# LayerNorm, single-head attention and complex tensor-train feed-forward with residual

A Trainium2 kernel in raw Bass for eight cores, and a series of changes to it. Each change is traced through the code, then its result is given.

Each core handles one batch of 4096 rows. In the prologue the vector, scalar and gpsimd engines normalise 32 row tiles, which DMA transposes place in `XT`, while the tensor engine transposes W3, folds W3 and W4 into `W34`, and b3 and W4 into `cb`, through the `fold` list of 18 blocks over four PSUM banks (`obank`), and forms `A` from W1 and W2. The value tiles go to `V`, and the complex weights are expanded from their factors into `Wf`. The main loop takes 32 query tiles: scores go through four ring banks, the vector engine finds the row maximum, the scalar engine takes exponentials, DMA transposes them into `ET`, and the tensor engine accumulates values in `po` and the feed-forward products in `pf`. Each engine runs its own program, and explicit semaphores with counted waits are all that order one engine against another.

## The reference

~~~python
import numpy as np
import jax
import jax.numpy as jnp
def _softmax(x, axis=-1):
    return jax.nn.softmax(x, axis=axis)
def _gelu(x):
    return jax.nn.gelu(x, approximate=True)
def _silu(x):
    return jax.nn.silu(x)
def _sigmoid(x):
    return jax.nn.sigmoid(x)
def _layernorm(x, axis=-1, eps=1e-5):
    m = jnp.mean(x, axis=axis, keepdims=True)
    v = jnp.var(x, axis=axis, keepdims=True)
    return (x - m) / jnp.sqrt(v + eps)
def _scatter_add(tgt, idx, src, axis=0):
    return tgt.at[idx].add(src)
def _segment_sum(src, seg, n):
    return jax.ops.segment_sum(src, seg, n)
kernel_name = 'mk_prb_d1_jaxref_1024_ab427d'
def setup_inputs(seed: int = 0):
    np.random.seed(seed)
    _w = jnp.asarray
    def _L0_attn_setup():
        import jax, jax.numpy as jnp
        import numpy as np
        import math
        D_MODEL = 1024
        EMB = 1024
        key = jax.random.key(seed)
        ks = jax.random.split(key, 9)
        s = 1.0 / math.sqrt(EMB)
        x = jax.random.normal(ks[0], (4, 2048, EMB), dtype=jnp.float32)
        W1 = jax.random.uniform(ks[1], (EMB, EMB), minval=-s, maxval=s)
        b1 = jax.random.uniform(ks[2], (EMB,), minval=-s, maxval=s)
        W2 = jax.random.uniform(ks[3], (EMB, EMB), minval=-s, maxval=s)
        b2 = jax.random.uniform(ks[4], (EMB,), minval=-s, maxval=s)
        W3 = jax.random.uniform(ks[5], (EMB, EMB), minval=-s, maxval=s)
        b3 = jax.random.uniform(ks[6], (EMB,), minval=-s, maxval=s)
        W4 = jax.random.uniform(ks[7], (EMB, EMB), minval=-s, maxval=s)
        b4 = jax.random.uniform(ks[8], (EMB,), minval=-s, maxval=s)
        return {'x': x, 'W1': W1, 'b1': b1, 'W2': W2, 'b2': b2, 'W3': W3, 'b3': b3, 'W4': W4, 'b4': b4}
    _L0_attn_in = _L0_attn_setup()
    def _L0_ffn_setup():
        import jax, jax.numpy as jnp
        import numpy as np
        OUT_FEATURES = 512
        IN_FEATURES = 512
        def _unfold_tt(G1, G2):
            W = jnp.einsum('abcd,cefg->abefdg', G1, G2)
            return W.reshape(OUT_FEATURES, IN_FEATURES)
        key = jax.random.key(seed)
        ks = jax.random.split(key, 5)
        std = np.sqrt(2.0 / IN_FEATURES).astype(np.float32)
        x = jax.random.normal(ks[0], (8, 4096, 2 * IN_FEATURES), dtype=jnp.float32)
        G1_R = jax.random.uniform(ks[1], (1, 32, 4, 32), jnp.float32, -std, std)
        G2_R = jax.random.uniform(ks[2], (4, 16, 1, 16), jnp.float32, -std, std)
        G1_I = jax.random.uniform(ks[3], (1, 32, 4, 32), jnp.float32, -std, std)
        G2_I = jax.random.uniform(ks[4], (4, 16, 1, 16), jnp.float32, -std, std)
        bias_real = jnp.zeros((OUT_FEATURES,), jnp.float32)
        bias_imag = jnp.zeros((OUT_FEATURES,), jnp.float32)
        return {'x': x, 'G1_R': G1_R, 'G2_R': G2_R, 'G1_I': G1_I, 'G2_I': G2_I, 'bias_real': bias_real, 'bias_imag': bias_imag}
    _L0_ffn_in = _L0_ffn_setup()
    _d = {
        "L0_attn_x": _L0_attn_in["x"],
        "L0_attn_W1": _L0_attn_in["W1"],
        "L0_attn_b1": _L0_attn_in["b1"],
        "L0_attn_W2": _L0_attn_in["W2"],
        "L0_attn_b2": _L0_attn_in["b2"],
        "L0_attn_W3": _L0_attn_in["W3"],
        "L0_attn_b3": _L0_attn_in["b3"],
        "L0_attn_W4": _L0_attn_in["W4"],
        "L0_attn_b4": _L0_attn_in["b4"],
        "L0_ffn_G1_R": _L0_ffn_in["G1_R"],
        "L0_ffn_G2_R": _L0_ffn_in["G2_R"],
        "L0_ffn_G1_I": _L0_ffn_in["G1_I"],
        "L0_ffn_G2_I": _L0_ffn_in["G2_I"],
        "L0_ffn_bias_real": _L0_ffn_in["bias_real"],
        "L0_ffn_bias_imag": _L0_ffn_in["bias_imag"],
    }
    _x0 = _d["L0_attn_x"]
    _d["L0_attn_x"] = jax.random.normal(jax.random.fold_in(jax.random.key(seed), 1), (8, 4096, 1024), dtype=_x0.dtype)
    del _x0
    return _d
def reference(L0_attn_x, L0_attn_W1, L0_attn_b1, L0_attn_W2, L0_attn_b2, L0_attn_W3, L0_attn_b3, L0_attn_W4, L0_attn_b4, L0_ffn_G1_R, L0_ffn_G2_R, L0_ffn_G1_I, L0_ffn_G2_I, L0_ffn_bias_real, L0_ffn_bias_imag):
    def _L0_attn_ref(x, W1, b1, W2, b2, W3, b3, W4, b4):
        import jax, jax.numpy as jnp
        import numpy as np
        import math
        D_MODEL = 1024
        EMB = 1024
        Q = x @ W1 + b1
        K = x @ W2 + b2
        V = x @ W3 + b3
        scale = 1.0 / math.sqrt(D_MODEL)
        scores = jnp.einsum('bse,bte->bst', Q, K) * scale
        attn = jax.nn.softmax(scores, axis=-1)
        out = jnp.einsum('bst,bte->bse', attn, V)
        return out @ W4 + b4
    def _L0_ffn_ref(x, G1_R, G2_R, G1_I, G2_I, bias_real, bias_imag):
        import jax, jax.numpy as jnp
        import numpy as np
        OUT_FEATURES = 512
        IN_FEATURES = 512
        def _unfold_tt(G1, G2):
            W = jnp.einsum('abcd,cefg->abefdg', G1, G2)
            return W.reshape(OUT_FEATURES, IN_FEATURES)
        W_real = _unfold_tt(G1_R, G2_R)
        W_imag = _unfold_tt(G1_I, G2_I)
        x_real, x_imag = jnp.split(x, 2, axis=-1)
        out_real = x_real @ W_real.T - x_imag @ W_imag.T + bias_real
        out_imag = x_real @ W_imag.T + x_imag @ W_real.T + bias_imag
        return jnp.concatenate([out_real, out_imag], axis=-1)
    x = L0_attn_x
    xn = _layernorm(x, axis=-1)
    x = x + _L0_attn_ref(xn, L0_attn_W1, L0_attn_b1, L0_attn_W2, L0_attn_b2, L0_attn_W3, L0_attn_b3, L0_attn_W4, L0_attn_b4) + _L0_ffn_ref(xn, L0_ffn_G1_R, L0_ffn_G2_R, L0_ffn_G1_I, L0_ffn_G2_I, L0_ffn_bias_real, L0_ffn_bias_imag)
    return x
~~~

## The kernel

This version passes the check below.

~~~python
import numpy as np
import concourse.bass as bass
import concourse.mybir as mybir
from concourse.bass_utils import run_bass_kernel_spmd
from contextlib import ExitStack
F32 = mybir.dt.float32
BF16 = mybir.dt.bfloat16
AF = mybir.ActivationFunctionType
ALU = mybir.AluOpType
AX = mybir.AxisListType
D = 1024
NCORES = 8
SCALE = 0.03125
T = 4096
NT = T // 128
NTB = T // 512
NGRP = NT // 4
AFOLD = 16
def build_nc():
    nc = bass.Bass("TRN2", target_bir_lowering=False,
                   dynamic_dma_scratch_size=8192)
    x_d = nc.dram_tensor("x", [T, D], F32, kind="ExternalInput").ap()
    w1_d = nc.dram_tensor("W1", [D, D], F32, kind="ExternalInput").ap()
    b1_d = nc.dram_tensor("b1", [D], F32, kind="ExternalInput").ap()
    w2_d = nc.dram_tensor("W2", [D, D], F32, kind="ExternalInput").ap()
    b2_d = nc.dram_tensor("b2", [D], F32, kind="ExternalInput").ap()
    w3_d = nc.dram_tensor("W3", [D, D], F32, kind="ExternalInput").ap()
    b3_d = nc.dram_tensor("b3", [D], F32, kind="ExternalInput").ap()
    w4_d = nc.dram_tensor("W4", [D, D], F32, kind="ExternalInput").ap()
    b4_d = nc.dram_tensor("b4", [D], F32, kind="ExternalInput").ap()
    g1r_d = nc.dram_tensor("G1R", [1, 32, 4, 32], F32, kind="ExternalInput").ap()
    g2r_d = nc.dram_tensor("G2R", [4, 16, 1, 16], F32, kind="ExternalInput").ap()
    g1i_d = nc.dram_tensor("G1I", [1, 32, 4, 32], F32, kind="ExternalInput").ap()
    g2i_d = nc.dram_tensor("G2I", [4, 16, 1, 16], F32, kind="ExternalInput").ap()
    br_d = nc.dram_tensor("brl", [512], F32, kind="ExternalInput").ap()
    bi_d = nc.dram_tensor("bim", [512], F32, kind="ExternalInput").ap()
    out_d = nc.dram_tensor("out", [T, D], F32, kind="ExternalOutput").ap()
    es = ExitStack()
    E = es.enter_context
    XT = E(nc.sbuf_tensor("XT", [128, 8, T], BF16))
    V = E(nc.sbuf_tensor("V", [128, NT, D], BF16))
    A = E(nc.sbuf_tensor("A", [128, 8, D], BF16))
    Wf = E(nc.sbuf_tensor("Wf", [128, 4, 1536], BF16))
    S = E(nc.sbuf_tensor("S", [128, 2048], F32))
    Et = E(nc.sbuf_tensor("Et", [128, 4096], BF16))
    ET = E(nc.sbuf_tensor("ET", [128, 2, 32, 128], BF16))
    GT = E(nc.sbuf_tensor("GT", [128, 8, 512], BF16))
    xr = E(nc.sbuf_tensor("xr", [128, 2, D], F32))
    cb = E(nc.sbuf_tensor("cb", [128, D], F32))
    ub = E(nc.sbuf_tensor("ub", [128, D], F32))
    XS = E(nc.sbuf_tensor("XS", [128, 4, 128], BF16))
    junk = E(nc.sbuf_tensor("junk", [128, D], BF16))
    b1c = E(nc.sbuf_tensor("b1c", [128, 8], BF16))
    cc = E(nc.sbuf_tensor("cc", [128, 9], F32))
    su = E(nc.sbuf_tensor("su", [128, 1], F32))
    nsc = E(nc.sbuf_tensor("nsc", [128, 1], F32))
    rstd = E(nc.sbuf_tensor("rstd", [128, NT], F32))
    nmr = E(nc.sbuf_tensor("nmr", [128, NT], F32))
    c2 = E(nc.sbuf_tensor("c2", [128, NT], F32))
    mx8 = E(nc.sbuf_tensor("mx8", [128, 8], F32))
    mxv = E(nc.sbuf_tensor("mxv", [128, 1], F32))
    mxr = E(nc.sbuf_tensor("mxr", [128, 1], F32))
    rraw = E(nc.sbuf_tensor("rraw", [128, 1], F32))
    rrow = E(nc.sbuf_tensor("rrow", [128, 1], F32))
    ngm = E(nc.sbuf_tensor("ngm", [128, 1], F32))
    r8 = E(nc.sbuf_tensor("r8", [128, 2, 2], F32))
    rsm = E(nc.sbuf_tensor("rsm", [128, 1], F32))
    rrv = E(nc.sbuf_tensor("rrv", [128, 1], F32))
    xg = [S[:, 0:1024], S[:, 1024:2048], xr[:, 0, :], Et[:, 2048:4096].bitcast(F32)]
    b4_in = xr[:, 1, :]
    bias_in = GT[:, 0:4, :].rearrange("p a n -> p (a n)").bitcast(F32)
    W3raw = V[:, 8:16, :]
    W4raw = V[:, 16:24, :]
    W2raw = V[:, 24:32, :]
    W2T = V[:, 16:24, :]
    W1raw = A
    W1T = V[:, 24:32, :]
    W3T = XT[:, :, 3072:4096]
    W4half = [W4raw[:, :, 0:512], W4raw[:, :, 512:1024]]
    W34 = ET[:, :, :, :].rearrange("p a b c -> p (a b c)").rearrange("p (k n) -> p k n", k=8)
    ident = XS[:, 0, :]
    bn6 = XS[:, 1, 0:96].bitcast(F32).rearrange("p (s n) -> p s n", s=4)
    bn2 = XS[:, 1, 96:112].bitcast(F32).rearrange("p (s n) -> p s n", s=4)
    vep = XS[:, 1, 112:120].bitcast(F32).unsqueeze(2)
    sd1 = XS[:, 1, 120:128].bitcast(F32).unsqueeze(2)
    xnn = [Et[:, 0:1024], Et[:, 1024:2048]]
    aflat = A[:, :, :].rearrange("p a n -> p (a n)").bitcast(F32)
    g1e = [aflat[:, 512 * ri:512 * (ri + 1)].rearrange("p (q d g) -> p q d g", q=4, d=8)
           for ri in range(2)]
    g2e = [aflat[0:64, 1024 + 128 * ri:1152 + 128 * ri].rearrange("p (d g) -> p d g", d=8)
           for ri in range(2)]
    g1x = [Wf[:, :, 1024 + 256 * ri:1280 + 256 * ri].bitcast(F32)
           .rearrange("p q (b c) -> p q b c", b=32) for ri in range(2)]
    g2x = [junk[:, 128 * ri:128 * (ri + 1)].bitcast(F32).rearrange("p (c e) -> p c e", c=4)
           for ri in range(2)]
    identF = aflat[:, 2432:2560]
    g1n = [aflat[:, 2560 + 32 * ri:2592 + 32 * ri] for ri in range(2)]
    g2n = [aflat[0:64, 2624 + 16 * ri:2640 + 16 * ri] for ri in range(2)]
    bn8 = aflat[0:24, 2656:2784]
    gtf = GT[:, :, :].rearrange("p a n -> p (a n)").bitcast(F32)
    wacc, wtmp = [gtf[:, 1024 * v:1024 * (v + 1)]
                  .rearrange("p (q b e) -> p q b e", q=2, b=32) for v in range(2)]
    rep = ub[:, :].bitcast(BF16).rearrange("p (s j n) -> p s j n", s=2, j=8)
    b2rep = rep[:, 0]
    b3rep = rep[:, 1]
    ring = E(nc.psum_tensor("ring", [128, 2048], F32))
    po = E(nc.psum_tensor("po", [128, 1024], F32))
    pf = E(nc.psum_tensor("pf", [128, 1024], F32))
    bank = [ring[:, 512 * b:512 * (b + 1)] for b in range(4)]
    pt = [bank[b].bitcast(BF16).rearrange("p (j n) -> p j n", j=8) for b in range(2)]
    big = [po, pf]
    obank = [po[:, 0:512], po[:, 512:1024], pf[:, 0:512], pf[:, 512:1024]]
    fold = ([(0, 0), (1, 0), (8, 0), (2, 0), (3, 0), (8, 1)] + [(m, 1) for m in range(4)]
            + [(m, h) for m in range(4, 8) for h in range(2)])
    gps = [bank[2], bank[3]]
    g2ps = [pf[:, 512:576], pf[:, 576:640]]
    bps = pf[:, 640:664]
    def sem(name):
        return E(nc.semaphore(name))
    s_gtp, s_w3tp, s_w34m = sem("gtp"), sem("w3tp"), sem("w34m")
    s_vmm = sem("vmm")
    s_cm, s_am, s_ubm = sem("cm"), sem("am"), sem("ubm")
    s_gmm, s_smm, s_pv, s_pvl = sem("gmm"), sem("smm"), sem("pv"), sem("pvl")
    s_k1, s_k2, s_k3 = sem("k1"), sem("k2"), sem("k3")
    s_pt = [sem("pt0"), sem("pt1")]
    s_idf, s_g1e, s_rep, s_cbe = sem("idf"), sem("g1e"), sem("rep"), sem("cbe")
    s_wdv = sem("wdv")
    s_bns, s_bna, s_vep, s_nmr = sem("bns"), sem("bna"), sem("vep"), sem("nmr")
    s_c, s_ub, s_su, s_c2 = sem("c"), sem("ub"), sem("su"), sem("c2")
    s_smx, s_mxc, s_rraw, s_rrow = sem("smx"), sem("mxc"), sem("rraw"), sem("rrow")
    s_mxr, s_ngm, s_rs = sem("mxr"), sem("ngm"), sem("rs")
    s_add1, s_add2, s_add3 = sem("add1"), sem("add2"), sem("add3")
    s_rr, s_cmb = sem("rr"), sem("cmb")
    s_g2e, s_g1x, s_g2x = sem("g2e"), sem("g1x"), sem("g2x")
    s_ln, s_rstd, s_w34e = sem("ln"), sem("rstd"), sem("w34e")
    s_vev, s_ae, s_gev, s_scp, s_exp = sem("vev"), sem("ae"), sem("gev"), sem("scp"), sem("exp")
    s_id, s_nsc, s_lnap, s_wsum, s_cba = sem("id"), sem("nsc"), sem("lnap"), sem("wsum"), sem("cba")
    s_xs = sem("xs")
    d_g, d_bb, d_bc = sem("d_g"), sem("d_bb"), sem("d_bc")
    d_w2, d_w1 = sem("d_w2"), sem("d_w1")
    d_w4 = [sem("d_w4a"), sem("d_w4b")]
    d_w3 = [sem(f"d_w3{k}") for k in range(4)]
    d_xg = [sem(f"d_xg{k}") for k in range(4)]
    d_xt = [sem("d_xt0"), sem("d_xt1")]
    d_w2t, d_w1t = sem("d_w2t"), sem("d_w1t")
    d_xr = [sem("d_xr0"), sem("d_xr1")]
    d_t = [sem("d_t0"), sem("d_t1")]
    d_out = [sem("d_out0"), sem("d_out1")]
    def rows(k):
        return slice(k * 128, (k + 1) * 128)
    def sync_program(e):
        for ri, (g1, g2) in enumerate(((g1r_d, g2r_d), (g1i_d, g2i_d))):
            e.dma_start(g1n[ri], bass.AP(g1.tensor, 0, [[32, 128], [1, 32]])).then_inc(d_g, 16)
            e.dma_start(g2n[ri], bass.AP(g2.tensor, 0, [[16, 64], [1, 16]])).then_inc(d_g, 16)
        for s, b_d in enumerate((b1_d, b2_d, b3_d)):
            e.dma_start(bn8[8 * s:8 * s + 8, :], bass.AP(b_d.tensor, 0, [[128, 8], [1, 128]])
                        ).then_inc(d_bc, 16)
        e.wait_ge(d_w3[2], 16)
        for k in range(4):
            e.dma_start(xg[k], x_d[rows(k), :]).then_inc(d_xg[k], 16)
        for k in range(NT):
            e.wait_ge(s_lnap, k + 1)
            e.dma_start_transpose(XT[:, :, rows(k)], xnn[k % 2]).then_inc(d_xt[k % 2], 16)
            if k + 4 < NT:
                e.dma_start(xg[k % 4], x_d[rows(k + 4), :]).then_inc(d_xg[k % 4], 16)
            if 4 <= k < 12:
                if k == 4:
                    e.wait_ge(d_w2, 64)
                    e.wait_ge(s_w34e, 18)
                e.dma_start_transpose(W2T[:, :, rows(k - 4)], W2raw[:, k - 4, :]
                                      ).then_inc(d_w2t, 16)
            elif 13 <= k < 17:
                if k == 13:
                    e.wait_ge(d_w1, 64)
                    e.wait_ge(d_w2t, 128)
                for m in (2 * (k - 13), 2 * (k - 13) + 1):
                    e.dma_start_transpose(W1T[:, :, rows(m)], W1raw[:, m, :]
                                          ).then_inc(d_w1t, 16)
        e.dma_start(b4_in, bass.AP(b4_d.tensor, 0, [[0, 128], [1, 1024]])).then_inc(d_bb, 16)
        e.wait_ge(s_wdv, 28)
        e.dma_start(bias_in[:, 0:512], bass.AP(br_d.tensor, 0, [[0, 128], [1, 512]])
                    ).then_inc(d_bb, 16)
        e.dma_start(bias_in[:, 512:1024], bass.AP(bi_d.tensor, 0, [[0, 128], [1, 512]])
                    ).then_inc(d_bb, 16)
        e.wait_ge(s_lnap, NT)
        e.dma_start(xr[:, 0, :], x_d[rows(0), :]).then_inc(d_xr[0], 16)
        e.wait_ge(s_cbe, 2)
        e.dma_start(xr[:, 1, :], x_d[rows(1), :]).then_inc(d_xr[1], 16)
        for i in range(NT):
            if i == 0:
                e.wait_ge(s_vmm, NT)
            elif i >= 2:
                e.wait_ge(s_pv, i - 1)
            for h in (1, 0):
                e.wait_ge(s_exp, 2 * i + 2 - h)
                e.dma_start_transpose(
                    ET[:, i % 2, 16 * h:16 * h + 16, :],
                    Et[:, 2048 * h:2048 * (h + 1)]).then_inc(d_t[h], 16)
            if i >= 1:
                o = i - 1
                e.wait_ge(s_cmb, o + 1)
                e.dma_start(out_d[rows(o), :], xr[:, o % 2, :]).then_inc(d_out[o % 2], 16)
                if i + 1 < NT:
                    e.wait_ge(d_out[o % 2], 16 * (o // 2 + 1))
                    e.dma_start(xr[:, o % 2, :], x_d[rows(i + 1), :]
                                ).then_inc(d_xr[o % 2], 16)
        o = NT - 1
        for h in range(2):
            e.wait_ge(s_cmb, NT + h)
            e.dma_start(out_d[rows(o), h * 512:(h + 1) * 512],
                        xr[:, o % 2, h * 512:(h + 1) * 512]).then_inc(d_out[o % 2], 16)
        e.wait_ge(d_out[0], 16 * (NT // 2))
        e.wait_ge(d_out[1], 16 * (NT // 2 + 1))
    def gpsimd_program(e):
        e.memset(ident[:, :], 0.0).then_inc(s_id, 1)
        e.wait_ge(s_id, 1)
        e.affine_select(out=ident[:, :], in_=ident[:, :],
                        compare_op=ALU.not_equal, fill=1.0, base=0,
                        pattern=[[-1, 128]], channel_multiplier=1).then_inc(s_id, 1)
        def load_w4(h):
            e.dma_start(W4half[h], w4_d[:, 512 * h:512 * (h + 1)]
                        .rearrange("(c p) n -> p c n", p=128)).then_inc(d_w4[h], 16)
        def load_pair(dst, src, k, done):
            e.dma_start(dst[:, 2 * k:2 * k + 2, :],
                        src[256 * k:256 * (k + 1), :]
                        .rearrange("(c p) n -> p c n", p=128)).then_inc(done, 16)
        load_w4(0)
        load_pair(W3raw, w3_d, 0, d_w3[0])
        load_pair(W3raw, w3_d, 1, d_w3[1])
        load_w4(1)
        load_pair(W3raw, w3_d, 2, d_w3[2])
        load_pair(W3raw, w3_d, 3, d_w3[3])
        load_pair(W2raw, w2_d, 0, d_w2)
        load_pair(W2raw, w2_d, 1, d_w2)
        e.memset(nsc[:, :], -SCALE).then_inc(s_nsc, 1)
        def ln_apply(k):
            e.wait_ge(s_nmr, k + 1)
            if k >= 2:
                e.wait_ge(d_xt[k % 2], 16 * (k // 2))
            e.tensor_scalar(xnn[k % 2], xg[k % 4], rstd[:, k:k + 1], nmr[:, k:k + 1],
                            ALU.mult, ALU.add).then_inc(s_lnap, 1)
        for k in range(NT):
            ln_apply(k)
            if k in (1, 3):
                load_pair(W2raw, w2_d, 2 + k // 2, d_w2)
            elif k in (5, 7, 9, 11):
                if k == 5:
                    e.wait_ge(s_gtp, 3)
                load_pair(W1raw, w1_d, (k - 5) // 2, d_w1)
        e.wait_ge(s_wdv, 28)
        e.tensor_tensor(Wf[:, :, 1024:1536], Wf[:, :, 0:512], Wf[:, :, 512:1024],
                        ALU.add).then_inc(s_wsum, 1)
        e.wait_ge(s_wsum, 1)
        e.tensor_tensor(Wf[:, :, 512:1024], Wf[:, :, 512:1024], Wf[:, :, 0:512],
                        ALU.subtract).then_inc(s_wsum, 1)
        e.wait_ge(s_cbe, 2)
        for i in range(NT):
            if i == 0:
                e.wait_ge(d_xt[0], 16 * (NT // 2))
                e.wait_ge(d_xt[1], 16 * (NT // 2))
            else:
                e.wait_ge(s_k1, i)
            e.tensor_tensor(XS[:, :, :], XT[:, 0:4, rows(i)], XT[:, 4:8, rows(i)],
                            ALU.add).then_inc(s_xs, 1)
            e.wait_ge(s_rraw, i + 1)
            e.tensor_tensor(xr[:, i % 2, :], xr[:, i % 2, :], cb[:, :],
                            ALU.add).then_inc(s_cba, 1)
    def vector_program(e):
        def stats(k):
            s = k % 4
            e.wait_ge(d_xg[k % 4], 16 * (k // 4 + 1))
            e.bn_stats(bn6[:, s, 0:6], xg[k % 4][:, 0:512]).then_inc(s_bns, 1)
            e.bn_stats(bn6[:, s, 6:12], xg[k % 4][:, 512:1024]).then_inc(s_bns, 1)
            e.wait_ge(s_bns, 2 * k + 2)
            e.bn_aggr(bn2[:, s, :], bn6[:, s, :]).then_inc(s_bna, 1)
            e.wait_ge(s_bna, k + 1)
            e.tensor_scalar_add(vep[:, s, :], bn2[:, s, 1:2], 1e-5).then_inc(s_vep, 1)
        def shift(k):
            e.wait_ge(s_rstd, k + 1)
            e.tensor_scalar(nmr[:, k:k + 1], bn2[:, k % 4, 0:1], rstd[:, k:k + 1], -1.0,
                            ALU.mult, ALU.mult).then_inc(s_nmr, 1)
        def step(k):
            if k + 3 < NT:
                shift(k + 3)
            if k + 4 < NT:
                stats(k + 4)
        def evict_w3(m):
            e.wait_ge(s_w3tp, m + 1)
            e.tensor_copy(W3T[:, :, rows(m)], pt[0]).then_inc(s_pt[0], 1)
        def weight_op(n):
            chunk, i = divmod(n, 7)
            ri, qp = divmod(chunk, 2)
            ws = [128, 2, 32, 16]
            qs = slice(2 * qp, 2 * qp + 2)
            if n:
                e.wait_ge(s_wdv, n)
            if i == 0 or i % 2 == 1:
                c = (i + 1) // 2
                e.tensor_tensor(wtmp if i else wacc,
                                g1x[ri][:, qs, :, c].unsqueeze(3).broadcast_to(ws),
                                g2x[ri][:, c, :].unsqueeze(1).unsqueeze(1).broadcast_to(ws),
                                ALU.mult).then_inc(s_wdv, 1)
            else:
                dst = (Wf[:, qs, 512 * ri:512 * (ri + 1)]
                       .rearrange("p q (b e) -> p q b e", b=32))
                e.tensor_tensor(dst if i == 6 else wacc, wacc, wtmp, ALU.add
                                ).then_inc(s_wdv, 1)
        def weight_ops(n0, n1):
            for n in range(n0, n1):
                weight_op(n)
        e.wait_ge(s_id, 2)
        e.tensor_copy(identF, ident[:, :]).then_inc(s_idf, 1)
        e.wait_ge(d_g, 64)
        for ri in range(2):
            e.tensor_copy(g1e[ri], g1n[ri].rearrange("p (q d) -> p q d", q=4)
                          .unsqueeze(3).broadcast_to([128, 4, 8, 16])).then_inc(s_g1e, 1)
        e.wait_ge(s_gtp, 3)
        for ri in range(2):
            e.tensor_copy(g2x[ri].rearrange("p c e -> p (c e)"), g2ps[ri]).then_inc(s_g2x, 1)
        evict_w3(0)
        e.tensor_copy(b1c[:, :], bps[:, 0:8]).then_inc(s_rep, 1)
        for s in range(2):
            e.tensor_copy(rep[:, s], bps[:, 8 * s + 8:8 * s + 16].unsqueeze(2)
                          .broadcast_to([128, 8, 128])).then_inc(s_rep, 1)
        evict_w3(2)
        e.wait_ge(s_g2x, 2)
        e.wait_ge(s_g1x, 2)
        weight_ops(0, 7)
        evict_w3(4)
        evict_w3(6)
        stats(0)
        stats(1)
        shift(0)
        stats(2)
        shift(1)
        shift(2)
        stats(3)
        for k in range(AFOLD):
            step(k)
        e.wait_ge(s_cm, 1)
        e.tensor_copy(cc[:, :], bank[2][:, 0:9]).then_inc(s_c, 1)
        weight_ops(7, 12)
        for h in range(2):
            e.wait_ge(s_ubm, 2)
            e.tensor_copy(ub[:, 512 * h:512 * (h + 1)], bank[2 + h]).then_inc(s_ub, 1)
        weight_ops(12, 21)
        e.wait_ge(s_ub, 2)
        e.reduce_sum(su[:, :], ub[:, :], axis=AX.X).then_inc(s_su, 1)
        for k in range(AFOLD, NT):
            step(k)
            if k < AFOLD + 7:
                weight_op(21 + k - AFOLD)
        e.wait_ge(d_bb, 48)
        e.wait_ge(s_w34e, 6)
        e.tensor_add(cb[:, :], cb[:, :], b4_in).then_inc(s_cbe, 1)
        e.wait_ge(s_cbe, 1)
        e.tensor_add(cb[:, :], cb[:, :], bias_in).then_inc(s_cbe, 1)
        e.wait_ge(s_su, 1)
        e.wait_ge(s_nmr, NT)
        e.tensor_scalar(c2[:, :], nmr[:, :], su[:, 0:1], cc[:, 8:9],
                        ALU.mult, ALU.add).then_inc(s_c2, 1)
        def add_k12(i):
            s = i % 2
            e.wait_ge(s_cba, i + 1)
            e.wait_ge(s_k2, i + 1)
            e.tensor_add(xr[:, s, 512:1024], xr[:, s, 512:1024], pf[:, 512:1024]
                         ).then_inc(s_add2, 1)
            e.wait_ge(s_k1, i + 1)
            e.wait_ge(s_add2, i + 1)
            both = xr[:, s, :].rearrange("p (h n) -> p h n", h=2)
            e.tensor_add(both, both, pf[:, 0:512].unsqueeze(1).broadcast_to([128, 2, 512])
                         ).then_inc(s_add1, 1)
        def sub_k3(i):
            s = i % 2
            e.wait_ge(s_k3, i + 1)
            e.wait_ge(s_add1, i + 1)
            e.tensor_sub(xr[:, s, 0:512], xr[:, s, 0:512], pf[:, 512:1024]
                         ).then_inc(s_add3, 1)
        def combine(o):
            e.wait_ge(s_exp, 2 * o + 2)
            e.reduce_sum(rsm[:, :], r8[:, o % 2, :], axis=AX.X).then_inc(s_rs, 1)
            e.wait_ge(s_rs, o + 1)
            e.reciprocal(rrv[:, :], rsm[:, :]).then_inc(s_rr, 1)
            e.wait_ge(s_rr, o + 1)
            e.wait_ge(s_add3, o + 1)
        e.wait_ge(s_nsc, 1)
        e.wait_ge(s_c2, 1)
        for i in range(NT):
            for tb in range(NTB):
                e.wait_ge(s_smm, NTB * i + tb + 1)
                e.reduce_max(mx8[:, tb:tb + 1], bank[tb % 4], axis=AX.X).then_inc(s_smx, 1)
                if tb == (6 if i == 1 else 2) and i >= 1:
                    sub_k3(i - 1)
                if tb == 6:
                    e.wait_ge(d_xr[i % 2], 16 * (i // 2 + 1))
                    e.scalar_tensor_tensor(junk[:, :], xr[:, i % 2, :], 1.0, ub[:, :],
                                           ALU.mult, ALU.mult,
                                           accum_out=rraw[:, :]).then_inc(s_rraw, 1)
                    e.wait_ge(s_rraw, i + 1)
                    e.tensor_scalar(rrow[:, :], rraw[:, :], rstd[:, i:i + 1],
                                    c2[:, i:i + 1], ALU.mult, ALU.add).then_inc(s_rrow, 1)
            e.wait_ge(s_smx, NTB * (i + 1))
            e.reduce_max(mxv[:, :], mx8[:, :], axis=AX.X).then_inc(s_mxc, 1)
            e.wait_ge(s_mxc, i + 1)
            e.wait_ge(s_rrow, i + 1)
            e.tensor_add(mxr[:, :], mxv[:, :], rrow[:, :]).then_inc(s_mxr, 1)
            e.wait_ge(s_mxr, i + 1)
            if i >= 1:
                e.wait_ge(s_exp, 2 * i)
            e.scalar_tensor_tensor(ngm[:, :], mxr[:, :], rrow[:, 0:1], nsc[:, :],
                                   ALU.subtract, ALU.mult).then_inc(s_ngm, 1)
            add_k12(i)
            if i >= 1:
                o = i - 1
                combine(o)
                e.wait_ge(s_pv, o + 1)
                e.scalar_tensor_tensor(xr[:, o % 2, :], po[:, :], rrv[:, 0:1],
                                       xr[:, o % 2, :], ALU.mult, ALU.add).then_inc(s_cmb, 1)
        o = NT - 1
        sub_k3(o)
        combine(o)
        for h in range(2):
            hs = slice(h * 512, (h + 1) * 512)
            e.wait_ge(s_pvl, h + 1)
            e.scalar_tensor_tensor(xr[:, o % 2, hs], po[:, hs], rrv[:, 0:1],
                                   xr[:, o % 2, hs], ALU.mult, ALU.add).then_inc(s_cmb, 1)
    def scalar_program(e):
        def ln_rstd(k):
            e.wait_ge(s_vep, k + 1)
            e.activation(sd1[:, k % 4, :], vep[:, k % 4, :], AF.Ln).then_inc(s_ln, 1)
            e.wait_ge(s_ln, k + 1)
            e.activation(rstd[:, k:k + 1], sd1[:, k % 4, :], AF.Exp,
                         scale=-0.5).then_inc(s_rstd, 1)
        def evict_v(k):
            e.wait_ge(s_vmm, k + 1)
            e.activation(V[:, k, :], big[(k + 1) % 2][:, :], AF.Identity).then_inc(s_vev, 1)
        def step(k):
            if k >= 1 and k != AFOLD:
                evict_v(k - 1)
            if k + 4 < NT:
                ln_rstd(k + 4)
        def evict_g(g):
            for c in range(8):
                e.wait_ge(s_gmm, 8 * g + c + 1)
                if c == 0:
                    if g == 0:
                        e.wait_ge(s_cbe, 2)
                        e.wait_ge(s_c, 1)
                    else:
                        e.wait_ge(s_smm, NTB * 4 * g)
                e.activation(GT[:, c, :], bank[c % 4], AF.Identity,
                             bias=cc[:, c:c + 1]).then_inc(s_gev, 1)
        def evict_w3(m):
            e.wait_ge(s_w3tp, m + 1)
            e.activation(W3T[:, :, rows(m)], pt[1], AF.Identity).then_inc(s_pt[1], 1)
        def evict_w34(n0, n1):
            for n in range(n0, n1):
                m, h = fold[n]
                hs = slice(512 * h, 512 * (h + 1))
                e.wait_ge(s_w34m, n + 1)
                e.activation(W34[:, m, hs] if m < 8 else cb[:, hs], obank[n % 4],
                             AF.Identity).then_inc(s_w34e, 1)
        e.wait_ge(d_g, 64)
        for ri in range(2):
            e.activation(g2e[ri], g2n[ri].unsqueeze(1).broadcast_to([64, 8, 16]),
                         AF.Identity).then_inc(s_g2e, 1)
        for ri in range(2):
            e.wait_ge(s_gtp, ri + 1)
            e.activation(g1x[ri], gps[ri].rearrange("p (q b c) -> p q b c", q=4, b=32), AF.Identity
                         ).then_inc(s_g1x, 1)
        evict_w3(1)
        evict_w34(0, 3)
        evict_w3(3)
        evict_w34(3, 8)
        evict_w3(5)
        evict_w34(8, 12)
        evict_w3(7)
        evict_w34(12, 14)
        ln_rstd(0)
        evict_w34(14, 16)
        ln_rstd(1)
        evict_w34(16, 18)
        ln_rstd(2)
        ln_rstd(3)
        for k in range(AFOLD):
            step(k)
        evict_v(AFOLD - 1)
        for n in range(8):
            e.wait_ge(s_am, n + 1)
            e.activation(A[:, n, :], big[(n + 1) % 2][:, :], AF.Identity).then_inc(s_ae, 1)
        for k in range(AFOLD, NT - 1):
            step(k)
            if k == NT - 2:
                evict_g(0)
        evict_v(NT - 2)
        evict_v(NT - 1)
        for i in range(NT):
            for tb in range(4):
                e.wait_ge(s_smx, NTB * i + tb + 1)
                if i >= 1 and tb == 0:
                    e.wait_ge(s_exp, 2 * i)
                e.activation(S[:, tb * 512:(tb + 1) * 512], bank[tb],
                             AF.Identity).then_inc(s_scp, 1)
            e.wait_ge(s_ngm, i + 1)
            if i >= 1:
                e.wait_ge(d_t[1], 16 * i)
            e.activation(Et[:, 2048:4096], ring[:, :], AF.Exp, bias=ngm[:, 0:1],
                         scale=SCALE, accum_out=r8[:, i % 2, 1:2]).then_inc(s_exp, 1)
            if i >= 1:
                e.wait_ge(d_t[0], 16 * i)
            e.wait_ge(s_scp, 4 * i + 4)
            e.activation(Et[:, 0:2048], S[:, :], AF.Exp, bias=ngm[:, 0:1],
                         scale=SCALE, accum_out=r8[:, i % 2, 0:1]).then_inc(s_exp, 1)
            if i % 4 == 3 and i + 1 < NT:
                evict_g(i // 4 + 1)
    def tensor_program(e):
        def group(q, src, done, m):
            if q >= 2:
                e.wait_ge(s_pt[q % 2], q // 2)
            for j in range(8):
                tp = e.transpose(pt[q % 2][:, j, :], src(j), ident[:, :])
            tp.then_inc(done, 1)
        def w3_tps(m):
            e.wait_ge(d_w3[m // 2], 16)
            group(m, lambda j: W3raw[:, m, rows(j)], s_w3tp, m)
        def v_tile(k):
            e.wait_ge(d_xt[k % 2], 16 * (k // 2 + 1))
            if k == 0:
                e.wait_ge(s_w34e, 18)
            elif k in (AFOLD, AFOLD + 1):
                e.wait_ge(s_ae, k - AFOLD + 7)
            else:
                e.wait_ge(s_vev, k - 1)
            for h in range(2):
                for j in range(8):
                    mm = e.matmul(big[(k + 1) % 2][:, h * 512:(h + 1) * 512],
                                  XT[:, j, rows(k)], W34[:, j, h * 512:(h + 1) * 512],
                                  start=(j == 0), stop=(j == 7))
            mm.then_inc(s_vmm, 1)
        def g_group(g):
            for c in range(8):
                if c >= 4:
                    e.wait_ge(s_gev, 8 * g + c - 3)
                elif g >= 1:
                    e.wait_ge(s_exp, 2 * (4 * g - 1) + 1)
                elif c == 0:
                    e.wait_ge(s_ae, 8)
                    e.wait_ge(s_ub, 2)
                for k in range(8):
                    mm = e.matmul(bank[c % 4], A[:, k, rows(c)],
                                  XT[:, k, g * 512:(g + 1) * 512],
                                  start=(k == 0), stop=(k == 7))
                mm.then_inc(s_gmm, 1)
        e.wait_ge(s_idf, 1)
        for ri in range(2):
            e.wait_ge(s_g1e, ri + 1)
            for q in range(4):
                mm = e.matmul(gps[ri][:, rows(q)],
                              g1e[ri][:, q].rearrange("p d g -> p (d g)"), identF,
                              start=True, stop=True)
            mm.then_inc(s_gtp, 1)
        e.wait_ge(s_g2e, 2)
        for ri in range(2):
            e.matmul(g2ps[ri], g2e[ri].rearrange("p d g -> p (d g)"), identF[0:64, 0:64],
                     start=True, stop=True)
        e.wait_ge(d_bc, 48)
        e.matmul(bps, bn8, identF[0:24, 0:24], start=True, stop=True).then_inc(s_gtp, 1)
        def fold34(n0, n1):
            for n in range(n0, n1):
                m, h = fold[n]
                e.wait_ge(d_w4[h], 16)
                if m < 8:
                    e.wait_ge(s_pt[m % 2], m // 2 + 1)
                else:
                    e.wait_ge(s_rep, 3)
                if n == 3:
                    e.wait_ge(s_g2x, 2)
                elif n >= 4:
                    e.wait_ge(s_w34e, n - 3)
                for j in range(8):
                    mm = e.matmul(obank[n % 4],
                                  W3T[:, j, rows(m)] if m < 8 else b3rep[:, j, :],
                                  W4half[h][:, j, :], start=(j == 0), stop=(j == 7))
                mm.then_inc(s_w34m, 1)
        w3_tps(0)
        w3_tps(1)
        fold34(0, 3)
        w3_tps(2)
        w3_tps(3)
        fold34(3, 8)
        w3_tps(4)
        w3_tps(5)
        fold34(8, 12)
        w3_tps(6)
        w3_tps(7)
        fold34(12, 18)
        for k in range(AFOLD):
            v_tile(k)
        e.wait_ge(d_w2t, 128)
        e.wait_ge(s_pt[0], 4)
        e.wait_ge(s_pt[1], 4)
        for m in range(8):
            for j in range(8):
                e.matmul(bank[2][:, m:m + 1], W2T[:, j, rows(m)], b1c[:, j:j + 1],
                         start=(j == 0), stop=(j == 7))
        for j in range(8):
            mm = e.matmul(bank[2][:, 8:9], b2rep[:, j, :], b1c[:, j:j + 1],
                          start=(j == 0), stop=(j == 7))
        mm.then_inc(s_cm, 1)
        e.wait_ge(d_w1t, 128)
        for m in range(8):
            if m < 2:
                e.wait_ge(s_vev, AFOLD - 1 + m)
            else:
                e.wait_ge(s_ae, m - 1)
            for h in range(2):
                for j in range(8):
                    mm = e.matmul(big[(m + 1) % 2][:, h * 512:(h + 1) * 512],
                                  W1T[:, j, rows(m)], W2T[:, j, h * 512:(h + 1) * 512],
                                  start=(j == 0), stop=(j == 7))
            mm.then_inc(s_am, 1)
            if m == 1:
                e.wait_ge(s_c, 1)
                for h in range(2):
                    for j in range(8):
                        mm = e.matmul(bank[2 + h], b2rep[:, j, :],
                                      W1T[:, j, h * 512:(h + 1) * 512],
                                      start=(j == 0), stop=(j == 7))
                    mm.then_inc(s_ubm, 1)
        for k in range(AFOLD, NT):
            if k == NT - 2:
                g_group(0)
            v_tile(k)
        def scores(i, blocks):
            for tb in blocks:
                if tb == 0 and i % 4 == 0:
                    e.wait_ge(s_gev, 8 * (i // 4) + 8)
                if tb >= 4:
                    e.wait_ge(s_scp, 4 * i + tb - 3)
                elif tb == 0 and i % 4 != 0:
                    e.wait_ge(s_exp, 2 * (i - 1) + 1)
                for c in range(8):
                    mm = e.matmul(bank[tb % 4], GT[:, c, rows(i % 4)],
                                  XT[:, c, tb * 512:(tb + 1) * 512],
                                  start=(c == 0), stop=(c == 7))
                mm.then_inc(s_smm, 1)
        def ffn12(i):
            if i == 0:
                e.wait_ge(s_wsum, 2)
                e.wait_ge(s_vev, NT - 1)
            else:
                e.wait_ge(s_add3, i)
            for c in range(4):
                mm = e.matmul(pf[:, 512:1024], XT[:, c, rows(i)], Wf[:, c, 512:1024],
                              start=(c == 0), stop=(c == 3))
            mm.then_inc(s_k2, 1)
            e.wait_ge(s_xs, i + 1)
            if i >= 1:
                e.wait_ge(s_add1, i)
            for c in range(4):
                mm = e.matmul(pf[:, 0:512], XS[:, c, :], Wf[:, c, 0:512],
                              start=(c == 0), stop=(c == 3))
            mm.then_inc(s_k1, 1)
        def ffn3(i):
            e.wait_ge(s_add2, i + 1)
            for c in range(4):
                mm = e.matmul(pf[:, 512:1024], XT[:, 4 + c, rows(i)], Wf[:, c, 1024:1536],
                              start=(c == 0), stop=(c == 3))
            mm.then_inc(s_k3, 1)
        def values(i, h):
            if h == 1:
                if i == 0:
                    e.wait_ge(s_vev, NT)
                else:
                    e.wait_ge(s_cmb, i)
            e.wait_ge(d_t[h], 16 * (i + 1))
            for tj in range(16 * h, 16 * h + 16):
                for v in range(2):
                    mm = e.matmul(po[:, v * 512:(v + 1) * 512], ET[:, i % 2, tj, :],
                                  V[:, tj, v * 512:(v + 1) * 512],
                                  start=(tj == 16), stop=(tj == 15))
            if h == 0:
                mm.then_inc(s_pv, 1)
        for i in range(NT):
            scores(i, range(4))
            if i == 1:
                ffn3(0)
            scores(i, range(4, NTB))
            ffn12(i)
            if i >= 1:
                values(i - 1, 1)
                ffn3(i)
            if i % 4 == 3 and i + 1 < NT:
                g_group(i // 4 + 1)
            if i >= 1:
                values(i - 1, 0)
        e.wait_ge(s_cmb, NT - 1)
        e.wait_ge(d_t[1], 16 * NT)
        e.wait_ge(d_t[0], 16 * NT)
        for h in range(2):
            for tj in range(32):
                mm = e.matmul(po[:, h * 512:(h + 1) * 512], ET[:, 1, tj, :],
                              V[:, tj, h * 512:(h + 1) * 512],
                              start=(tj == 0), stop=(tj == 31))
            mm.then_inc(s_pvl, 1)
    with nc.Block() as block:
        block.sync(sync_program)
        block.gpsimd(gpsimd_program)
        block.vector(vector_program)
        block.tensor(tensor_program)
        block.scalar(scalar_program)
    es.close()
    nc.finalize()
    return nc
def kernel(L0_attn_x, L0_attn_W1, L0_attn_b1, L0_attn_W2, L0_attn_b2,
           L0_attn_W3, L0_attn_b3, L0_attn_W4, L0_attn_b4,
           L0_ffn_G1_R, L0_ffn_G2_R, L0_ffn_G1_I, L0_ffn_G2_I,
           L0_ffn_bias_real, L0_ffn_bias_imag):
    x = np.ascontiguousarray(np.asarray(L0_attn_x, dtype=np.float32))
    assert x.shape == (NCORES, T, D)
    c32 = lambda a: np.ascontiguousarray(np.asarray(a, dtype=np.float32))
    shared = {
        "W1": c32(L0_attn_W1), "b1": c32(L0_attn_b1),
        "W2": c32(L0_attn_W2), "b2": c32(L0_attn_b2),
        "W3": c32(L0_attn_W3), "b3": c32(L0_attn_b3),
        "W4": c32(L0_attn_W4), "b4": c32(L0_attn_b4),
        "G1R": c32(L0_ffn_G1_R), "G2R": c32(L0_ffn_G2_R),
        "G1I": c32(L0_ffn_G1_I), "G2I": c32(L0_ffn_G2_I),
        "brl": c32(L0_ffn_bias_real), "bim": c32(L0_ffn_bias_imag),
    }
    nc = build_nc()
    in_maps = [dict(shared, x=np.ascontiguousarray(x[b])) for b in range(NCORES)]
    res = run_bass_kernel_spmd(nc, in_maps, core_ids=list(range(NCORES)))
    out = np.stack([res.results[b]["out"] for b in range(NCORES)], axis=0)
    return out.astype(np.float32)
~~~

## The check

Each version is built for the chip and then run in the instruction-level simulator with its race detector on. The run must end, and the outputs must be finite and agree with the reference within bounds. A version can fail by a data race (a PSUM bank conflict among them), a semaphore race, a deadlock, NaN or inf, wrong values, a read of memory that it has not written, or a refusal by the build. The simulator fills memory that was never written with NaN and refuses most reads of bytes that still belong to an earlier tile.

## Change 1, to the kernel above

~~~diff
--- before.py
+++ after.py
@@ -110,7 +110,7 @@
     pt = [bank[b].bitcast(BF16).rearrange("p (j n) -> p j n", j=8) for b in range(2)]
     big = [po, pf]
     obank = [po[:, 0:512], po[:, 512:1024], pf[:, 0:512], pf[:, 512:1024]]
-    fold = ([(0, 0), (1, 0), (8, 0), (2, 0), (3, 0), (8, 1)] + [(m, 1) for m in range(4)]
+    fold = ([(8, 0)] + [(m, 0) for m in range(4)] + [(8, 1)] + [(m, 1) for m in range(4)]
             + [(m, h) for m in range(4, 8) for h in range(2)])
     gps = [bank[2], bank[3]]
     g2ps = [pf[:, 512:576], pf[:, 576:640]]
@@ -317,11 +317,11 @@
         e.wait_ge(s_gtp, 3)
         for ri in range(2):
             e.tensor_copy(g2x[ri].rearrange("p c e -> p (c e)"), g2ps[ri]).then_inc(s_g2x, 1)
-        evict_w3(0)
         e.tensor_copy(b1c[:, :], bps[:, 0:8]).then_inc(s_rep, 1)
         for s in range(2):
             e.tensor_copy(rep[:, s], bps[:, 8 * s + 8:8 * s + 16].unsqueeze(2)
                           .broadcast_to([128, 8, 128])).then_inc(s_rep, 1)
+        evict_w3(0)
         evict_w3(2)
         e.wait_ge(s_g2x, 2)
         e.wait_ge(s_g1x, 2)
@@ -468,8 +468,9 @@
             e.wait_ge(s_gtp, ri + 1)
             e.activation(g1x[ri], gps[ri].rearrange("p (q b c) -> p q b c", q=4, b=32), AF.Identity
                          ).then_inc(s_g1x, 1)
+        evict_w34(0, 1)
         evict_w3(1)
-        evict_w34(0, 3)
+        evict_w34(1, 3)
         evict_w3(3)
         evict_w34(3, 8)
         evict_w3(5)
@@ -582,9 +583,10 @@
                                   W3T[:, j, rows(m)] if m < 8 else b3rep[:, j, :],
                                   W4half[h][:, j, :], start=(j == 0), stop=(j == 7))
                 mm.then_inc(s_w34m, 1)
+        fold34(0, 1)
         w3_tps(0)
         w3_tps(1)
-        fold34(0, 3)
+        fold34(1, 3)
         w3_tps(2)
         w3_tps(3)
         fold34(3, 8)
~~~

The change moves the (8, 0) block to the front of `fold`, runs it before the first W3 transposes, and reorders the vector and scalar evictions to suit. Two things are to be checked: whether the waits on `s_rep`, `s_w34m` and `s_pt` can all be met in the new engine orders, and whether `g2ps` and `bps` are fully read before `fold34` overwrites `obank[3]`.

Block 0 is now (8, 0), and `fold34(0, 1)` runs it before `w3_tps(0)`. It waits for `d_w4[0]` at 16 and `s_rep` at 3. The vector engine makes those three increments with the `b1c` copy and the two `rep` copies, which need only `s_gtp` at 3, posted earlier by the tensor engine. Block 0 lifts `s_w34m` to 1, which releases `evict_w34(0, 1)`.

`w3_tps(0)` and `w3_tps(1)` skip the `s_pt` wait because `q` is below 2. They bring `s_w3tp` to 2, so `evict_w3(0)` and `evict_w3(1)` raise both `s_pt` to 1, which blocks 1 and 2, (0, 0) and (1, 0), require. `w3_tps(2)` and `w3_tps(3)` then lead both to 2 for blocks 3 and 4. Every wait is met.

`obank[3]` is `pf[:, 512:1024]`; `g2ps` fills columns 512 to 639 and `bps` 640 to 663. The first fold block to write it is block 3, which waits for `s_g2x` at 2, both `g2ps` copies. The three reads of `bps` are those counted by `s_rep`, awaited at block 0 in the same stream. Blocks 0 to 2 write `po` and `pf[:, 0:512]`, so both views are read first.

Verdict: it passes the check.

Result: the version passed the check.

## Change 2, on top of change 1

~~~diff
--- before.py
+++ after.py
@@ -583,10 +583,9 @@
                                   W3T[:, j, rows(m)] if m < 8 else b3rep[:, j, :],
                                   W4half[h][:, j, :], start=(j == 0), stop=(j == 7))
                 mm.then_inc(s_w34m, 1)
-        fold34(0, 1)
         w3_tps(0)
         w3_tps(1)
-        fold34(1, 3)
+        fold34(0, 3)
         w3_tps(2)
         w3_tps(3)
         fold34(3, 8)
~~~

The change drops the separate `fold34(0, 1)` call, so the tensor engine runs the first fold block after `w3_tps(0)` and `w3_tps(1)`, inside `fold34(0, 3)`. Two things are to be checked: whether the scalar engine's `evict_w34(0, 1)` ahead of `evict_w3(1)` waits on nothing that needs `s_pt[1]`, and whether `b3rep` is complete before the (8, 0) block reads it.

The scalar engine's `evict_w34(0, 1)` waits for `s_w34m` at 1, the increment of block 0. That block is (8, 0): with `m` at 8 it takes the `s_rep` branch, and with `n` at 0 it takes neither the `s_g2x` nor the `s_w34e` wait. Ahead of it, `w3_tps(0)` and `w3_tps(1)` wait only for `d_w3[0]`, since `q >= 2` is false for both. So no `s_pt` count stands before block 0.

Once it completes, `evict_w3(1)` finds `s_w3tp` at 2 and raises `s_pt[1]` to 1, which block 2, (1, 0), requires. Block 1, (0, 0), takes `s_pt[0]` from the vector engine's `evict_w3(0)`. No circle forms.

`b3rep` is `rep[:, 1]`, filled from `bps[:, 16:24]` by the third of three copies that increment `s_rep`. The vector engine issues them before `evict_w3(0)`, after `s_gtp` at 3 says that `bps` is finished. A count of 3 requires all three copies, so `b3rep` is complete at block 0. The later copies into `ub` wait for `s_ubm` at 2, posted after every fold block, so it also stays intact.

Verdict: it passes the check.

Result: the version passed the check.

## Change 3, on top of change 2

~~~diff
--- before.py
+++ after.py
@@ -110,7 +110,7 @@
     pt = [bank[b].bitcast(BF16).rearrange("p (j n) -> p j n", j=8) for b in range(2)]
     big = [po, pf]
     obank = [po[:, 0:512], po[:, 512:1024], pf[:, 0:512], pf[:, 512:1024]]
-    fold = ([(8, 0)] + [(m, 0) for m in range(4)] + [(8, 1)] + [(m, 1) for m in range(4)]
+    fold = ([(0, 0), (1, 0), (8, 0), (2, 0), (3, 0), (8, 1)] + [(m, 1) for m in range(4)]
             + [(m, h) for m in range(4, 8) for h in range(2)])
     gps = [bank[2], bank[3]]
     g2ps = [pf[:, 512:576], pf[:, 576:640]]
@@ -317,11 +317,11 @@
         e.wait_ge(s_gtp, 3)
         for ri in range(2):
             e.tensor_copy(g2x[ri].rearrange("p c e -> p (c e)"), g2ps[ri]).then_inc(s_g2x, 1)
+        evict_w3(0)
         e.tensor_copy(b1c[:, :], bps[:, 0:8]).then_inc(s_rep, 1)
         for s in range(2):
             e.tensor_copy(rep[:, s], bps[:, 8 * s + 8:8 * s + 16].unsqueeze(2)
                           .broadcast_to([128, 8, 128])).then_inc(s_rep, 1)
-        evict_w3(0)
         evict_w3(2)
         e.wait_ge(s_g2x, 2)
         e.wait_ge(s_g1x, 2)
~~~

The change restores the earlier `fold` order and puts `evict_w3(0)` back before the `b1c` and `rep` copies, keeping the scalar engine's split eviction. Two things are to be checked: whether fold block 0 can finish without `evict_w3(1)`, which the scalar engine issues after `evict_w34(0, 1)`, and whether `bps` is fully read before `fold34` writes `obank[3]`.

Block 0 is (0, 0) and waits for `d_w4[0]` at 16 and `s_pt[0]` at 1. That increment comes from the vector engine's `evict_w3(0)`, which needs `s_gtp` at 3 and `s_w3tp` at 1, both posted by the tensor engine before `fold34(0, 3)`. `s_pt[1]` plays no part. Block 0 lifts `s_w34m` to 1, and `evict_w34(0, 1)` copies `obank[0]` into `W34[:, 0, 0:512]`.

The scalar engine then reaches `evict_w3(1)` with `s_w3tp` at 2 and lifts `s_pt[1]` to 1, which releases block 1, (1, 0). Block 2, (8, 0), needs `s_rep` at 3, given by the `b1c` and `rep` copies that follow `evict_w3(0)`. With `s_w34m` at 3, `evict_w34(1, 3)` ends, so the split delays `evict_w3(1)` without closing a circle.

`obank[3]` covers `bps` at `pf[:, 640:664]`, and block 3 is the first fold block to write it. Block 2 stands before it in the tensor stream and waits for all three `s_rep` increments, which are the three reads of `bps`. Block 3 itself waits for `s_g2x` at 2. Both sources are read before the overwrite.

Verdict: it passes the check.

Result: the version passed the check.

## Change 4, to the kernel above

~~~diff
--- before.py
+++ after.py
@@ -341,7 +341,7 @@
         e.tensor_copy(cc[:, :], bank[2][:, 0:9]).then_inc(s_c, 1)
         weight_ops(7, 12)
         for h in range(2):
-            e.wait_ge(s_ubm, 2)
+            e.wait_ge(s_ubm, h + 1)
             e.tensor_copy(ub[:, 512 * h:512 * (h + 1)], bank[2 + h]).then_inc(s_ub, 1)
         weight_ops(12, 21)
         e.wait_ge(s_ub, 2)
~~~

The change lets the vector engine copy each half of the `ub` result once `s_ubm` reaches `h + 1`, instead of waiting for both halves. Two things are to be checked: whether `bank[2]` holds its finished sum when `s_ubm` reaches 1, and whether all tensor-engine reads of `b2rep`, a view of `ub`, are finished before the copy into `ub[:, 0:512]`.

At `h = 0` eight matmuls sum into `bank[2]`, and the last carries the first `s_ubm` increment. The Trainium skill, "TensorE: Matmul & The Clock Gate", states that matmuls complete in program order, so at 1 that sum is final. The `h = 1` group writes `bank[3]`, a different bank, so the copy's source holds.

The destination does not. `rep` views `ub` as bf16, and `b2rep` is its first 1024 values, 2048 bytes: exactly `ub[:, 0:512]`. The `h = 1` matmuls read `b2rep[:, j, :]` for all eight `j` again, with no wait between the groups. The vector engine runs `cc` and five weight operations after `s_cm`, against 40 matmuls of 512 columns, so it most likely already stands at the wait when `s_ubm` reaches 1, and no semaphore holds it back after that.

Its copy then puts fp32 sums over bf16 biases still being read. The 512 low halves in each row are mantissa bits; read as bf16, one pattern in 256 has every exponent bit set, and all 128 partitions hold the same sums. The second group reads non-finite weights out of `ub`.

Verdict: it produces NaN or inf.

Result: the version produced NaN or inf.

~~~text
NonfiniteError: ub has 128 nan elements, 0.78125%
~~~
